# A change to a kernel

A Trainium2 kernel in raw Bass. Each change is traced through the code before it is run; then its result is given, and at the end why.

## The inputs

From the reference program:

~~~python
kernel_name = 'mk_dlrm_tower_d1_rec_r8_a99a77'
~~~

The reference program's inputs, by name, type and shape:

~~~text
dense_ctx: float32 [2048, 16]
ids: int32 [2048, 32]
tbl_0: float32 [125000, 64]
tbl_1: float32 [1000, 64]
tbl_2: float32 [1000, 64]
tbl_3: float32 [1000, 64]
tbl_4: float32 [12500, 64]
tbl_5: float32 [1250, 64]
tbl_6: float32 [12500, 64]
tbl_7: float32 [1250, 64]
tbl_8: float32 [1250, 64]
tbl_9: float32 [1000, 64]
tbl_10: float32 [1000, 64]
tbl_11: float32 [125000, 64]
tbl_12: float32 [12500, 64]
tbl_13: float32 [125000, 64]
tbl_14: float32 [12500, 64]
tbl_15: float32 [1000, 64]
tbl_16: float32 [1000, 64]
tbl_17: float32 [12500, 64]
tbl_18: float32 [12500, 64]
tbl_19: float32 [12500, 64]
tbl_20: float32 [1250, 64]
tbl_21: float32 [12500, 64]
tbl_22: float32 [1000, 64]
tbl_23: float32 [1000, 64]
tbl_24: float32 [1250, 64]
tbl_25: float32 [1000, 64]
tbl_26: float32 [1000, 64]
tbl_27: float32 [1000, 64]
tbl_28: float32 [1250, 64]
tbl_29: float32 [1250, 64]
tbl_30: float32 [1250, 64]
tbl_31: float32 [1000, 64]
W_top1: float32 [512, 512]
b_top1: float32 [512]
W_top2: float32 [512, 256]
b_top2: float32 [256]
W_top3: float32 [256, 1]
L0_rec_w: float32 [496, 64, 64]
~~~

## The kernel

This version passes the check below.

~~~python
from contextlib import ExitStack
import concourse.bass as bass
from concourse import mybir
BATCH, FIELDS, EMBED, CTX = 2048, 32, 64, 16
HID1, HID2 = 512, 256
P = 128
TILE = 512
TILES = BATCH // TILE
SUBS = TILE // P
DUOS = FIELDS // 2
PAIRS = FIELDS * (FIELDS - 1) // 2
KTILES = 4
MLP_STEPS = HID1 // P + HID2 // P + 1
GATHERS = 16 * 2 * SUBS
def pair_index(i, j):
    return i * (FIELDS - 1) - i * (i - 1) // 2 + j - i - 1
def order_units():
    units = [(m, q) for m in range(DUOS - 2, 0, -1) for q in range(DUOS - 1, m, -1)]
    units += [(m, m) for m in range(DUOS - 2, -1, -2)]
    return units + [(0, q) for q in range(DUOS - 1, 0, -1)]
UNITS = order_units()
NUNIT = len(UNITS)
FIRST_OF_DUO = [min(u for u, mq in enumerate(UNITS) if m in mq or (mq[0] == mq[1] == m - 1)) for m in range(DUOS)]
FINAL_OF_DUO = [max(u for u, mq in enumerate(UNITS) if m in mq or (mq[0] == mq[1] == m - 1)) for m in range(DUOS)]
ROUND = 4
ROUNDS = NUNIT // ROUND
ROUNDS_KT = ROUNDS // KTILES
W_PARTS = [(a, min(a + 16, NUNIT)) for a in (0, 1, 3, 6, 10, 15, 21)] + [(a, a + 20) for a in (28, 48, 68, 88, 108)]
W_PARTS = [(a, b) for (a, _), (b, _) in zip(W_PARTS, W_PARTS[1:] + [(NUNIT, 0)])]
MAIN = 3
E_SLOTS = 24
G_SLOTS = 8
LEAD = 6
MLP_AFTER = {4 * (n + 1): n for n in range(MLP_STEPS)}
def z_row(u, x, upper):
    kt, c = divmod(2 * u + x, 64)
    s, g = divmod(c, 4)
    return kt * P + 32 * g + 2 * s + upper
def w1_rows():
    rows, ctx = [0] * (KTILES * P), 0
    for u, (m, q) in enumerate(UNITS):
        for x in range(2):
            for upper in range(2):
                if m != q:
                    rows[z_row(u, x, upper)] = pair_index(2 * m + x, 2 * q + upper)
                elif upper != x:
                    k = m + 1 - x
                    rows[z_row(u, x, upper)] = pair_index(2 * k, 2 * k + 1)
                else:
                    rows[z_row(u, x, upper)] = PAIRS + ctx
                    ctx += 1
    return rows
def order_events():
    due = {}
    for t in range(TILES):
        for j in range(DUOS):
            m = DUOS - 1 - j
            lead = LEAD if t else (1 if j > 6 else 0)
            at = t * NUNIT + FIRST_OF_DUO[m] - lead
            if t and j < 4:
                at -= 2 * (3 - j)
            due.setdefault(max(at, 0), []).append(("duo", t, m))
    ev = []
    for t in range(TILES):
        for u in range(NUNIT):
            ev += due.get(t * NUNIT + u, [])
            ev.append(("unit", t, u))
            if u % ROUND == ROUND - 1:
                r = t * ROUNDS + u // ROUND - 1
                if r >= 0:
                    ev.append(("reduce", r // ROUNDS, r % ROUNDS))
                    if r % ROUNDS_KT == ROUNDS_KT - 1:
                        ev.append(("z", r // ROUNDS, r % ROUNDS // ROUNDS_KT))
            elif t and u % ROUND == 1 and u // ROUND + 1 in range(2, MLP_STEPS + 2):
                ev.append(("mlp", t - 1, u // ROUND - 1))
    ev += [("reduce", TILES - 1, ROUNDS - 1), ("z", TILES - 1, KTILES - 1)]
    return ev + [("mlp", TILES - 1, n) for n in range(MLP_STEPS)]
EVENTS = order_events()
EVICTED = {}
for _e in EVENTS:
    if _e[0] in ("duo", "mlp"):
        EVICTED[_e] = len(EVICTED) + 1
def dlrm_tower(nc, const, ids, wsrc, w1, w2, w3, b1, b2, ctx_t, tables, out):
    F32, I32 = mybir.dt.float32, mybir.dt.int32
    ALU, ACT = mybir.AluOpType, mybir.ActivationFunctionType
    LOW, UP = slice(0, EMBED), slice(EMBED, P)
    with ExitStack() as stack:
        def sb(name, shape, dt=F32):
            return stack.enter_context(nc.sbuf_tensor(name, shape, dt))
        def sem(name):
            return stack.enter_context(nc.semaphore(name))
        const_sb = sb("const_sb", [P, const.shape[1]])
        ident = const_sb[:, 0:P]
        sel = const_sb[:, P:P + 62]
        ctx_sel = const_sb[0:CTX, P + 62:].rearrange("p (g n) -> p g n", n=32)
        idx = sb("idx", [P, TILES, FIELDS * SUBS], I32)
        emb = sb("emb", [P, G_SLOTS, SUBS, P])
        e_t = sb("e_t", [P, E_SLOTS, TILE])
        w_sb = sb("w_sb", [P, NUNIT, P])
        prod = sb("prod", [P, 4 * ROUND, TILE])
        ctx_y = sb("ctx_y", [33, BATCH])
        ctx_sb, y_sb = ctx_y[0:CTX, :], ctx_y[32:33, :]
        z_sb = sb("z_sb", [P, KTILES, TILE])
        h1 = sb("h1", [P, HID1 // P, TILE])
        h2 = sb("h2", [P, HID2 // P, TILE])
        w1_sb = sb("w1_sb", [P, KTILES, HID1])
        w2_sb = sb("w2_sb", [P, HID1 // P, HID2])
        w3_sb = sb("w3_sb", [P, HID2 // P])
        b1_sb = sb("b1_sb", [P, HID1 // P])
        b2_sb = sb("b2_sb", [P, HID2 // P])
        main_ps = stack.enter_context(nc.psum_tensor("main_ps", [P, 2 * MAIN, TILE], F32))
        z_ps = stack.enter_context(nc.psum_tensor("z_ps", [P, TILE], F32))
        x_ps = stack.enter_context(nc.psum_tensor("x_ps", [P, TILE], F32))
        const_in = sem("const_in")
        mlp_in = sem("mlp_in")
        ctx_in = sem("ctx_in")
        idx_in = [sem("idx_first"), sem("idx_rest")]
        w_in = [sem(f"w_in{k}") for k in range(len(W_PARTS))]
        gathered = [sem(f"gathered{s}") for s in range(G_SLOTS)]
        transposed = sem("transposed")
        evicted = sem("evicted")
        mains = sem("mains")
        products = sem("products")
        reduced = sem("reduced")
        z_out = sem("z_out")
        mlp_ps = sem("mlp_ps")
        y_out = sem("y_out")
        block = stack.enter_context(nc.Block())
        def duo_number(t, m):
            return DUOS * t + DUOS - 1 - m
        def e_duo(t, m, n=1):
            s = duo_number(t, m) % E_SLOTS
            return e_t[:, s:s + n, :]
        def mlp_bank(t, n):
            return main_ps[:, n, :] if t == TILES - 1 and n < 2 * MAIN else x_ps[:, :]
        @block.gpsimd
        def _(pool):
            pool.wait_ge(idx_in[0], 16)
            pool.nop(nofuse=True)
            for t in range(TILES):
                if t == 1:
                    pool.wait_ge(idx_in[1], 16)
                    pool.nop(nofuse=True)
                for m in range(DUOS - 1, -1, -1):
                    n = duo_number(t, m)
                    if n >= G_SLOTS:
                        pool.wait_ge(transposed, n - G_SLOTS + 1)
                        pool.nop(nofuse=True)
                    for odd in range(2):
                        f = 2 * m + odd
                        for s in range(SUBS):
                            pool.indirect_dma_start(
                                out=emb[:, n % G_SLOTS, s, odd * EMBED:(odd + 1) * EMBED], out_offset=None,
                                in_=tables[f], in_offset=bass.IndirectOffsetOnAxis(
                                    ap=idx[:, t, f * SUBS + s:f * SUBS + s + 1], axis=0),
                            ).then_inc(gathered[n % G_SLOTS], 16)
            for s in range(G_SLOTS):
                pool.wait_ge(gathered[s], GATHERS * (TILES * DUOS // G_SLOTS))
        @block.sync
        def _(sp):
            sp.dma_start(idx[:, 0, :], ids[:, 0, :]).then_inc(idx_in[0], 16)
            sp.dma_start(const_sb[:, :], const).then_inc(const_in, 16)
            for k, (a, b) in enumerate(W_PARTS):
                sp.dma_start(w_sb[:, a:b, :], wsrc[:, a:b, :]).then_inc(w_in[k], 16)
                if k == 6:
                    sp.dma_start(idx[:, 1:, :], ids[:, 1:, :]).then_inc(idx_in[1], 16)
                    sp.dma_start(ctx_sb[:, :], ctx_t).then_inc(ctx_in, 16)
            for dst, src in ((w1_sb, w1), (w2_sb, w2)):
                sp.dma_start(dst[:, :, :], src).then_inc(mlp_in, 16)
            for dst, src in ((w3_sb, w3), (b1_sb, b1), (b2_sb, b2)):
                sp.dma_start(dst[:, :], src).then_inc(mlp_in, 16)
            sp.wait_ge(evicted, EVICTED["mlp", TILES - 1, MLP_STEPS - 1])
            sp.dma_start(out, y_sb[:, :]).then_inc(y_out, 16)
            sp.wait_ge(y_out, 16)
        @block.tensor
        def _(pe):
            def transpose_duo(t, m):
                n = duo_number(t, m)
                pe.wait_ge(gathered[n % G_SLOTS], GATHERS * (n // G_SLOTS + 1))
                before = EVICTED["duo", t, m] - 1
                if before:
                    pe.wait_ge(evicted, before)
                for s in range(SUBS):
                    last = nc.tensor.transpose(x_ps[:, s * P:(s + 1) * P], emb[:, n % G_SLOTS, s, :], ident)
                last.then_inc(transposed, 1)
            def main_products(t, u):
                m, q = UNITS[u]
                for d in range(DUOS):
                    if FIRST_OF_DUO[d] == u:
                        pe.wait_ge(evicted, EVICTED["duo", t, d])
                for k, (a, _) in enumerate(W_PARTS):
                    if t == 0 and u == a:
                        pe.wait_ge(w_in[k], 16)
                done = NUNIT * t + u - MAIN + 1
                if done > 0:
                    pe.wait_ge(products, done)
                slot = 2 * ((NUNIT * t + u) % MAIN)
                even, odd = (e_duo(t, m + 1), e_duo(t, m)) if m == q else (e_duo(t, m), e_duo(t, m))
                nc.tensor.matmul(main_ps[:, slot, :], w_sb[LOW, u, :], even[LOW, 0, :], start=True, stop=True)
                nc.tensor.matmul(main_ps[:, slot + 1, :], w_sb[UP, u, :], odd[UP, 0, :], start=True, stop=True)\
                  .then_inc(mains, 1)
            def reduce_round(t, r):
                kt = r // ROUNDS_KT
                if r % ROUNDS_KT == 0 and KTILES * t + kt > 0:
                    pe.wait_ge(z_out, KTILES * t + kt)
                pe.wait_ge(products, NUNIT * t + ROUND * (r + 1))
                if r == ROUNDS - 1 and t == 0:
                    pe.wait_ge(ctx_in, 16)
                for k in range(2 * ROUND):
                    c = 2 * ROUND * (r % ROUNDS_KT) + k
                    s, g = divmod(c, 4)
                    last = nc.tensor.matmul(z_ps[32 * g:32 * g + 32, :], sel[:, 30 - 2 * s:62 - 2 * s],
                                            prod[:, 2 * ROUND * (r % 2) + k, :], start=(s == 0), stop=(s == 15 and r < ROUNDS - 1))
                if r == ROUNDS - 1:
                    for g in range(4):
                        last = nc.tensor.matmul(z_ps[32 * g:32 * g + 32, :], ctx_sel[:, g, :],
                                                ctx_sb[:, t * TILE:(t + 1) * TILE], start=False, stop=True)
                last.then_inc(reduced, 1)
            def mlp(t, n):
                bank = mlp_bank(t, n)
                if t == 0 and n == 0:
                    pe.wait_ge(mlp_in, 5 * 16)
                pe.wait_ge(evicted, EVICTED["mlp", t, 0] - 1 if t == TILES - 1 and n else EVICTED["mlp", t, n] - 1)
                if t == TILES - 1:
                    pe.wait_ge(products, NUNIT * TILES)
                if n < HID1 // P:
                    w, x, m = w1_sb, z_sb, n
                elif n < MLP_STEPS - 1:
                    w, x, m = w2_sb, h1, n - HID1 // P
                else:
                    w, x, m = w3_sb, h2, 0
                depth = HID2 // P if x is h2 else KTILES
                for k in range(depth):
                    if n == 0 and k in (0, KTILES - 1):
                        pe.wait_ge(z_out, KTILES * (t + 1) - (k == 0))
                    if n == HID1 // P:
                        pe.wait_ge(evicted, EVICTED["mlp", t, k])
                    if x is h2:
                        pe.wait_ge(evicted, EVICTED["mlp", t, HID1 // P + k])
                        lhs, dst = w3_sb[:, k:k + 1], bank[0:1, :]
                    else:
                        lhs, dst = w[:, k, m * P:(m + 1) * P], bank[:, :]
                    last = nc.tensor.matmul(dst, lhs, x[:, k, :], start=(k == 0), stop=(k == depth - 1))
                last.then_inc(mlp_ps, 1)
            pe.wait_ge(const_in, 16)
            for kind, t, n in EVENTS:
                if kind == "duo":
                    transpose_duo(t, n)
                elif kind == "unit":
                    main_products(t, n)
                elif kind == "reduce":
                    reduce_round(t, n)
                elif kind == "mlp":
                    mlp(t, n)
        @block.vector
        def _(dve):
            for t in range(TILES):
                for u, (m, q) in enumerate(UNITS):
                    n = NUNIT * t + u
                    dve.wait_ge(mains, n + 1)
                    if n >= 2 * ROUND:
                        dve.wait_ge(reduced, n // ROUND - 1)
                    e_q = e_duo(t, m + 1, 2) if m == q else e_duo(t, q).to_broadcast([P, 2, TILE])
                    slot, s = 2 * (n % MAIN), 2 * (n % (2 * ROUND))
                    nc.vector.tensor_tensor(prod[:, s:s + 2, :], main_ps[:, slot:slot + 2, :], e_q, ALU.mult)\
                      .then_inc(products, 1)
        @block.scalar
        def _(act):
            def keep_duo(t, m):
                act.wait_ge(transposed, duo_number(t, m) + 1)
                past = duo_number(t, m) - E_SLOTS
                if past >= 0:
                    act.wait_ge(products, NUNIT * (past // DUOS) + FINAL_OF_DUO[DUOS - 1 - past % DUOS] + 1)
                nc.scalar.activation(e_duo(t, m)[:, 0, :], x_ps[:, :], ACT.Copy).then_inc(evicted, 1)
            def z_tile(t, kt):
                act.wait_ge(reduced, ROUNDS * t + ROUNDS_KT * (kt + 1))
                if kt == 0 and t > 0:
                    act.wait_ge(mlp_ps, MLP_STEPS * (t - 1) + HID1 // P)
                nc.scalar.activation(z_sb[:, kt, :], z_ps[:, :], ACT.Copy).then_inc(z_out, 1)
            def mlp(t, n):
                if t == 0 and n == 0:
                    act.wait_ge(mlp_in, 5 * 16)
                act.wait_ge(mlp_ps, MLP_STEPS * t + n + 1)
                bank = mlp_bank(t, n)
                if n < HID1 // P:
                    ins = nc.scalar.activation(h1[:, n, :], bank[:, :], ACT.Relu, bias=b1_sb[:, n:n + 1])
                elif n < MLP_STEPS - 1:
                    m = n - HID1 // P
                    ins = nc.scalar.activation(h2[:, m, :], bank[:, :], ACT.Relu, bias=b2_sb[:, m:m + 1])
                else:
                    ins = nc.scalar.activation(y_sb[:, t * TILE:(t + 1) * TILE], bank[0:1, :], ACT.Copy)
                ins.then_inc(evicted, 1)
            for kind, t, n in EVENTS:
                if kind == "duo":
                    keep_duo(t, n)
                elif kind == "z":
                    z_tile(t, n)
                elif kind == "mlp":
                    mlp(t, n)
def kernel(**inputs):
    import numpy as np
    import concourse.bacc as bacc
    from concourse.bass_utils import run_bass_kernel_spmd
    nc = bacc.Bacc("TRN2", target_bir_lowering=False, num_devices=1)
    a = {k: np.asarray(v) for k, v in inputs.items()}
    rows = w1_rows()
    const = np.zeros((P, P + 62 + 32 * 4), np.float32)
    const[:, :P] = np.eye(P, dtype=np.float32)
    const[:EMBED, P + 30] = 1
    const[EMBED:, P + 31] = 1
    for f in range(CTX):
        g, n = divmod(rows.index(PAIRS + f) % P, 32)
        const[f, P + 62 + 32 * g + n] = 1
    pair = a["L0_rec_w"]
    w = np.zeros((P, NUNIT, P), np.float32)
    for u, (m, q) in enumerate(UNITS):
        if m != q:
            for x in range(2):
                for upper in range(2):
                    w[64 * x:64 * x + 64, u, 64 * upper:64 * upper + 64] = pair[pair_index(2 * m + x, 2 * q + upper)]
        else:
            w[:64, u, 64:] = pair[pair_index(2 * m + 2, 2 * m + 3)]
            w[64:, u, :64] = pair[pair_index(2 * m, 2 * m + 1)].T
    arrays = {
        "const": const,
        "ids": a["ids"].reshape(TILES, SUBS, P, FIELDS).transpose(2, 0, 3, 1).reshape(P, TILES, FIELDS * SUBS),
        "w": w,
        "w1": a["W_top1"][rows].reshape(KTILES, P, HID1).transpose(1, 0, 2),
        "w2": a["W_top2"].reshape(HID1 // P, P, HID2).transpose(1, 0, 2),
        "w3": a["W_top3"].reshape(HID2 // P, P).T,
        "b1": a["b_top1"].reshape(HID1 // P, P).T,
        "b2": a["b_top2"].reshape(HID2 // P, P).T,
        "ctx": a["dense_ctx"].T,
    }
    for f in range(FIELDS):
        arrays[f"tbl_{f}"] = a[f"tbl_{f}"]
    arrays = {f"in_{k}": np.ascontiguousarray(v) for k, v in arrays.items()}
    ap = {k: nc.dram_tensor(k, v.shape, mybir.dt.from_np(v.dtype), kind="ExternalInput").ap()
          for k, v in arrays.items()}
    out = nc.dram_tensor("out_y", (1, BATCH), mybir.dt.float32, kind="ExternalOutput").ap()
    dlrm_tower(nc, ap["in_const"], ap["in_ids"], ap["in_w"], ap["in_w1"], ap["in_w2"], ap["in_w3"], ap["in_b1"],
               ap["in_b2"], ap["in_ctx"], [ap[f"in_tbl_{f}"] for f in range(FIELDS)], out)
    r = run_bass_kernel_spmd(nc, [arrays], core_ids=[0])
    return r.results[0]["out_y"].reshape(BATCH, 1)
~~~

## The check

Each version is built for the chip and then run in the instruction-level simulator with its race detector on. The run must end, and the outputs must be finite and agree with the reference within bounds. A version can fail by a data race, a semaphore race, a deadlock, NaN or inf, wrong values, a read of memory that it has not written, or a refusal by the build. The simulator fills memory that was never written with NaN and refuses most reads of bytes that still belong to an earlier tile. The race detector takes semaphore waits and drains, with what follows from them, as order. Queue order serves between TensorE's matmuls and transposes, except in the row-tile case below; on another engine it does not order a compute instruction's write after an earlier compute instruction's read, whatever the distance. It also counts as data races, when nothing orders them, two engines on one PSUM bank and 32-partition quadrant, reads included; two matmuls from different row tiles of one tiling mode into one bank and quadrant; and two Pool instructions in which different Q7 cores both read or both write the same 16 partitions, the cores being counted from each operand's start partition. A wait on an engine's compute instruction covers its earlier compute instructions. Most reads of SBUF or PSUM bytes last written under another tensor's name are refused, padding included.

## Change 1, to the kernel above

~~~diff
--- before.py
+++ after.py
@@ -22,16 +22,17 @@
 NUNIT = len(UNITS)
 FIRST_OF_DUO = [min(u for u, mq in enumerate(UNITS) if m in mq or (mq[0] == mq[1] == m - 1)) for m in range(DUOS)]
 FINAL_OF_DUO = [max(u for u, mq in enumerate(UNITS) if m in mq or (mq[0] == mq[1] == m - 1)) for m in range(DUOS)]
-ROUND = 4
+ROUND = 8
 ROUNDS = NUNIT // ROUND
 ROUNDS_KT = ROUNDS // KTILES
 W_PARTS = [(a, min(a + 16, NUNIT)) for a in (0, 1, 3, 6, 10, 15, 21)] + [(a, a + 20) for a in (28, 48, 68, 88, 108)]
 W_PARTS = [(a, b) for (a, _), (b, _) in zip(W_PARTS, W_PARTS[1:] + [(NUNIT, 0)])]
 MAIN = 3
-E_SLOTS = 24
-G_SLOTS = 8
+P_SLOTS = 12
+LAG = 4
+E_SLOTS = 20
+G_SLOTS = 4
 LEAD = 6
-MLP_AFTER = {4 * (n + 1): n for n in range(MLP_STEPS)}
 def z_row(u, x, upper):
     kt, c = divmod(2 * u + x, 64)
     s, g = divmod(c, 4)
@@ -65,14 +66,14 @@
         for u in range(NUNIT):
             ev += due.get(t * NUNIT + u, [])
             ev.append(("unit", t, u))
-            if u % ROUND == ROUND - 1:
+            if u % ROUND == LAG - 1:
                 r = t * ROUNDS + u // ROUND - 1
                 if r >= 0:
                     ev.append(("reduce", r // ROUNDS, r % ROUNDS))
                     if r % ROUNDS_KT == ROUNDS_KT - 1:
                         ev.append(("z", r // ROUNDS, r % ROUNDS // ROUNDS_KT))
-            elif t and u % ROUND == 1 and u // ROUND + 1 in range(2, MLP_STEPS + 2):
-                ev.append(("mlp", t - 1, u // ROUND - 1))
+            elif t and u % 4 == 1 and LAG < u < 4 * MLP_STEPS + 5:
+                ev.append(("mlp", t - 1, (u - 5) // 4))
     ev += [("reduce", TILES - 1, ROUNDS - 1), ("z", TILES - 1, KTILES - 1)]
     return ev + [("mlp", TILES - 1, n) for n in range(MLP_STEPS)]
 EVENTS = order_events()
@@ -97,7 +98,7 @@
         emb = sb("emb", [P, G_SLOTS, SUBS, P])
         e_t = sb("e_t", [P, E_SLOTS, TILE])
         w_sb = sb("w_sb", [P, NUNIT, P])
-        prod = sb("prod", [P, 4 * ROUND, TILE])
+        prod = sb("prod", [P, 2 * P_SLOTS, TILE])
         ctx_y = sb("ctx_y", [33, BATCH])
         ctx_sb, y_sb = ctx_y[0:CTX, :], ctx_y[32:33, :]
         z_sb = sb("z_sb", [P, KTILES, TILE])
@@ -210,7 +211,7 @@
                     c = 2 * ROUND * (r % ROUNDS_KT) + k
                     s, g = divmod(c, 4)
                     last = nc.tensor.matmul(z_ps[32 * g:32 * g + 32, :], sel[:, 30 - 2 * s:62 - 2 * s],
-                                            prod[:, 2 * ROUND * (r % 2) + k, :], start=(s == 0), stop=(s == 15 and r < ROUNDS - 1))
+                                            prod[:, (2 * (NUNIT * t + ROUND * r) + k) % (2 * P_SLOTS), :], start=(s == 0), stop=(s == 15 and r < ROUNDS - 1))
                 if r == ROUNDS - 1:
                     for g in range(4):
                         last = nc.tensor.matmul(z_ps[32 * g:32 * g + 32, :], ctx_sel[:, g, :],
@@ -258,10 +259,10 @@
                 for u, (m, q) in enumerate(UNITS):
                     n = NUNIT * t + u
                     dve.wait_ge(mains, n + 1)
-                    if n >= 2 * ROUND:
-                        dve.wait_ge(reduced, n // ROUND - 1)
+                    if n >= P_SLOTS:
+                        dve.wait_ge(reduced, (n - P_SLOTS) // ROUND + 1)
                     e_q = e_duo(t, m + 1, 2) if m == q else e_duo(t, q).to_broadcast([P, 2, TILE])
-                    slot, s = 2 * (n % MAIN), 2 * (n % (2 * ROUND))
+                    slot, s = 2 * (n % MAIN), 2 * (n % P_SLOTS)
                     nc.vector.tensor_tensor(prod[:, s:s + 2, :], main_ps[:, slot:slot + 2, :], e_q, ALU.mult)\
                       .then_inc(products, 1)
         @block.scalar
~~~

### Trace

1. The diff, hunk by hunk.
- Constants: `ROUND` 4→8, so `ROUNDS` and `ROUNDS_KT` change; new `P_SLOTS = 12` and `LAG = 4`; `E_SLOTS` 24→20; `G_SLOTS` 8→4; `MLP_AFTER` removed. This touches `e_t`, `emb`, the `gathered` semaphores and the `reduced` counts.
- `order_events`: the trigger for "reduce" and "z", and the trigger for "mlp".
- `prod`: shape `4 * ROUND` → `2 * P_SLOTS`, that is 16 → 24 rows of TILE.
- `reduce_round`: the index into `prod`.
- Vector loop: the `reduced` wait and the `prod` write slot.

2. Sizes first. `UNITS` has 105 pairs with m from 14 to 1, 8 diagonal units and 15 units with m = 0, giving NUNIT = 128. `ROUNDS` = 16 and `ROUNDS_KT` = 4. One k-tile covers 4·8 = 32 units, 64 columns, which matches `divmod(2 * u + x, 64)` in `z_row`. `MLP_AFTER` is used by no printed line.

3. SBUF space per partition. `prod` grows from 16 to 24 rows of 2048 bytes, +16384. `e_t` loses 4 rows, −8192. `emb` loses 4 slots of 4·128·4 = 2048 bytes, −8192. The net is 0 bytes, so the total equals that of the version that was built.

4. Event order. `u % 8 == 3` gives r = 16t + u//8 − 1. At t = 0, u = 3 this is −1 and is skipped; u = 11 gives r = 0; u = 123 gives r = 14; u = 3 of the next tile gives r = 15 of the former one. The last tile's r = 15 is appended after the loop. Every round occurs once. The "z" events fall at u = 35, 67, 99 and next-tile 3.

5. MLP events: `u % 4 == 1 and LAG < u < 4 * MLP_STEPS + 5` is 4 < u < 33, so u = 5, 9, ..., 29 with n = 0..6, seven steps. None of these u is 3 mod 8, so the `elif` swallows nothing. The old condition gave the same u values, so the interleaving of "duo" and "mlp", and hence `EVICTED`, keeps its numbering. z(t−1,3) at u = 3 precedes mlp 0 at u = 5.

6. Does the reduction read the slots that were written? Vector writes row `2 * (n % P_SLOTS)`; TensorE reads `(2 * (NUNIT * t + ROUND * r) + k) % (2 * P_SLOTS)`. Since 2(n mod 12) = 2n mod 24, both agree. At t = 0, r = 1, the rows are 16..23 and then 0..7: units 8..11 and 12..15. At t = 1, r = 0, unit 128 sits at slot 8, row 16, and the read begins at 256 mod 24 = 16. The modulus is taken per k, so a round wraps correctly, and no slice crosses the end because each matmul takes a single row.

7. Can Vector overwrite a row not yet reduced? Unit n reuses the row of n − 12, in global round (n − 12)//8, and `dve.wait_ge(reduced, (n - P_SLOTS) // ROUND + 1)` demands that round's increment. n = 12 waits 1; n = 20 waits 2; n = 511 waits 63, since 499//8 = 62. The increment hangs on the last matmul of a round, and the Trainium skill's page on TensorE states that matmuls complete in program order, so it covers the round. In the other direction `pe.wait_ge(products, NUNIT * t + ROUND * (r + 1))` covers all eight units.

8. Does the tighter ring deadlock? Let R be the global round. Before reduce R, TensorE issues units through 8R + 11, whose `products` wait is 8R + 9, so product 8R + 8 must finish. That product waits `reduced` ≥ (8R − 4)//8 + 1 = R, and rounds 0..R−1 are already issued. Reduce R itself needs product 8R + 7, which waits (8R − 5)//8 + 1 = R. At the end, unit 511 needs product 509, which waits 63; round 62 is issued at u = 123 of tile 3. No cycle appears.

9. Accumulation flags in `z_ps`. For r % 4 == 0, c = 0..3 has s = 0, one start per 32-partition group. c reaches 63 at r % 4 == 3, s = 15. For r = 15, stop passes to the ctx matmuls. A start clears bits over its bank and written quadrants, and each g is its own quadrant. `pe.wait_ge(z_out, KTILES * t + kt)` holds the next group until ScalarE has copied; `z_tile` waits `16t + 4(kt + 1)`, which matches the increments. Reduce 4 comes at u = 43 after z event 0 at u = 35, so the wait is satisfiable.

10. `E_SLOTS` = 20: does `e_duo(t, m + 1, 2)` stay in range and contiguous? Diagonal m is even, so `duo_number(t, m + 1)` = 16t + 14 − m is even; modulo 20 it is at most 18, and s + 1 ≤ 19 holds duo m.

11. Reuse of `e_t`. Write j = 15 − m. For j ≥ 4, the past duo is j − 4 of tile t − 1, with final unit 113 + (j − 4), or less than 128. The keep event for j = 4 falls before unit 128t, and its wait is `products` ≥ 128(t−1) + 114; j = 5 falls at 128t + 4 and waits 115 in that tile; j = 15 falls at 128t + 106 and waits 125 in it. For j < 4 the past duo belongs to tile t − 2. All of these products concern units that TensorE has already issued, and their `reduced` needs were issued too: unit 113 needs round (101)//8 = 12, at u = 107. `FINAL_OF_DUO` spans both the matmul operand m and the Vector operand q, and the product follows the unit's matmuls through `mains`, so both readers are finished. That also closes a deadlock of ScalarE in keep_duo.

12. New data in `e_t` is read only after `pe.wait_ge(evicted, EVICTED["duo", t, d])` at the duo's first unit; Vector inherits this through `mains`.

13. `G_SLOTS` = 4. Gather n waits `transposed` ≥ n − 3, so duo n − 4 has been transposed. TensorE waits 128·(n//4 + 1) on `gathered[n % 4]`. Could increments of duo n + 4 fill duo n's count, the hazard of DMAs sharing one semaphore? No: those gathers start only after the transpose that follows duo n's wait. The eight DMAs of one duo are awaited at their full 128. The final Pool wait is 128·16 = 2048, the exact total. That doubles the former 1024; no printed line says where a semaphore's limit lies, and none makes 2048 illegal.

14. `z_sb` reuse: z(t,0) at u = 35 waits `mlp_ps` ≥ 7(t−1) + 4, whose step n = 3 is issued at u = 17. The last tile's MLP into `main_ps` still waits `products` = 512. Main banks and the row halves are unaltered by the change.

15. Weighing: the riskiest new access is the Vector write into the 12-unit `prod` ring, whose period is not a multiple of the 8-unit round. It is closed by `dve.wait_ge(reduced, (n - P_SLOTS) // ROUND + 1)`, with the reading index using the global unit number. Slot counts, event counts and space are consistent, and no fault was found. The remaining doubt is a dependency at a tile boundary. The forecast is that the version should pass.

Verdict before the run: it passes the check (chance of passing: 94 in 100).

### Result

The version passed the check. It also gave the right result on a Trainium2 chip.

## Why change 1 passed

A near version failed with a data race:

~~~text
PsumBankConflict: PSUM bank conflict (core 0): PE WRITE(x_ps) and the earlier Activation READ(x_ps) both use PSUM bank 7, partitions 0-31, and nothing orders them: the earlier instruction is Activation instruction #55 and engine PE is only synchronized with Activation instructions through #54.
Prior Instruction I-6701 : ACT Activation wait:S[mlp_ps]>=8 out=[dt.float32@h1_set:[[2048, 128], [1, 512]]] in=[dt.float32@x_ps_set:[[512, 128], [1, 512]], dt.float32@b1_sb_set:[[4, 128], [1, 1]], 1, 0] func=ActivationFunctionType.Relu  update:S[evicted]++1
[cut]
~~~

From that version to this one:

~~~diff
--- before.py
+++ after.py
@@ -73,5 +73,5 @@
                     if r % ROUNDS_KT == ROUNDS_KT - 1:
                         ev.append(("z", r // ROUNDS, r % ROUNDS // ROUNDS_KT))
-            elif t and u % 4 == 1 and LAG < u < 4 * MLP_STEPS + 6 and (u - 5) // 4 >= 0:
+            elif t and u % 4 == 1 and LAG < u < 4 * MLP_STEPS + 5:
                 ev.append(("mlp", t - 1, (u - 5) // 4))
     ev += [("reduce", TILES - 1, ROUNDS - 1), ("z", TILES - 1, KTILES - 1)]
~~~

The tightest place is the event schedule, where the MLP steps of a finished tile are placed. The line `elif t and u % 4 == 1 and LAG < u < 4 * MLP_STEPS + 5` admits u = 5, 9, ..., 29, hence n = 0..6: exactly `MLP_STEPS` = 7.

The near version's bound is u < 34, so u = 33 also enters and emits ("mlp", t-1, 7). Its extra `(u - 5) // 4 >= 0` removes nothing. TensorE then increments `mlp_ps` eight times for tile 0, while `act.wait_ge(mlp_ps, MLP_STEPS * t + n + 1)` still counts seven per tile. For mlp(1, 0) that wait is 8, already met by the extra step.

The message fits: its instruction writes `h1`, waits `mlp_ps` >= 8 and reads `x_ps`. Counting Activation instructions before mlp(1, 0) there gives 32 duos of tiles 0 and 1, 6 of tile 2, 8 z copies and 8 MLP steps: 54, so it is #55. TensorE's `EVICTED["mlp", t, n] - 1` covers only what precedes #55. The PE write is likely mlp(1, 0)'s own matmul, the message naming only the tensor.

The deciding rule is in the code: increments per tile must equal the constant used in waits. The bank conflict itself is a rule of the skill's PSUM page and of the check.

The trace in hindsight. Step 5 decided it: u = 5 to 29, seven steps, with unchanged `EVICTED` order. One number is off by one: in step 8, unit 511 waits for `products` >= 509, which in that step's own numbering from 0 is product 508, not 509. Product 508 also waits for `reduced` >= 63, so the conclusion of step 8 stands. Recounted: unit 124 is the final unit for the duo behind j = 15, so its wait is 125; round 62 comes at u = 123; the final `gathered` count is 128·16 = 2048. Step 13 left open whether 2048 is too large for a semaphore; the simulator pass and the chip's right result settle it for this kernel. The closing doubt about a tile boundary is settled too. Step 15 named the `prod` ring as the riskiest access, while the near version broke in the schedule that step 5 had closed.

To carry over. When a change rewrites the condition that emits scheduled steps, list the admitted loop values and check that their count per tile equals the constant that the semaphore waits multiply by.
